# A change to a kernel

A Trainium2 kernel in raw Bass. Each change is traced through the code before it is run; then its result is given, and at the end why.

## The inputs

From the reference program:

~~~python
kernel_name = 'mk_vit_tower_cls_d2_tok_img768_r4_66144b'
~~~

The reference program's inputs, by name, type and shape:

~~~text
x: float32 [32, 3, 64, 64]
cls_tok: float32 [1, 1, 192]
L0_tok_W: float32 [192, 768]
L0_tok_b: float32 [192]
L0_attn_w_qkv: float32 [192, 576]
L0_attn_b_qkv: float32 [576]
L0_attn_w_l: float32 [12, 12]
L0_attn_b_l: float32 [12]
L0_attn_w_w: float32 [12, 12]
L0_attn_b_w: float32 [12]
L0_attn_w_proj: float32 [192, 192]
L0_attn_b_proj: float32 [192]
L0_ffn_norm_scale: float32 [192]
L0_ffn_gate_w: float32 [16, 192]
L0_ffn_gate_b: float32 [16]
L0_ffn_mlp1_w: float32 [16, 768, 192]
L0_ffn_mlp1_b: float32 [16, 768]
L0_ffn_mlp2_w: float32 [16, 192, 384]
L0_ffn_mlp2_b: float32 [16, 192]
L1_attn_Wb: float32 [192, 192]
L1_attn_bb: float32 [192]
L1_attn_Wd: float32 [192, 1]
L1_attn_bd: float32 [1]
L1_attn_Wi: float32 [192, 192]
L1_attn_bi: float32 [192]
L1_attn_gamma: float32 [192]
L1_attn_beta: float32 [192]
L1_ffn_router_w: float32 [192, 8]
L1_ffn_wi: float32 [8, 192, 768]
L1_ffn_wo: float32 [8, 768, 192]
~~~

## The kernel

This version passes the check below. Parts that the changes do not touch are left out, as marked.

~~~python
import math
from contextlib import ExitStack
import concourse.bass as bass
from concourse import mybir
F32 = mybir.dt.float32
F32R = mybir.dt.float32r
BF16 = mybir.dt.bfloat16
I32 = mybir.dt.int32
ALU = mybir.AluOpType
ACT = mybir.ActivationFunctionType
AX_X = mybir.AxisListType.X
IMAGES, PATCHES, DIM = 32, 16, 192
SEQ = PATCHES + 1
TOKENS = IMAGES * SEQ
IMG_TILE = 7
TILE = IMG_TILE * SEQ
NTILES = -(-IMAGES // IMG_TILE)
TILE_IMGS = [min(IMG_TILE, IMAGES - IMG_TILE * i) for i in range(NTILES)]
ROWS = [n * SEQ for n in TILE_IMGS]
HALF = TOKENS // 2
PAD_A = IMAGES // 2 - 2 * IMG_TILE
PAD_B = IMG_TILE - PAD_A
KA, KB = 128, DIM - 128
PIX = 768
PIXC = PIX // 128
# ... lines 26 to 29 left out
E0, F0, TOPK = 16, 384, 4
E1, F1 = 8, 768
# ... lines 32 to 34 left out
C0, C1 = F0 // 128, F1 // 128
W1C = 768
W2C0, W2C1 = C0 * DIM, C1 * DIM
# ... lines 38 to 53 left out
PK2, PK2_COLS = layout([
    ("scale", DIM), ("gb", E0), ("b1", E0 * 6), ("ball", 7), ("gamma", DIM), ("beta", DIM), ("sel", NBLK),
    ("wall_a", 7 * NBLK), ("gate_a", E0), ("rout_a", E1), ("wall_b", 7 * NBLK), ("gate_b", E0), ("rout_b", E1)])
COMB_HL, COMB_EXACT = 80, 96
COMB_ROWS = COMB_EXACT + E0
SPLIT2 = 2 * (7 * NBLK + E0 + E1)
RW, RW_COLS = layout([
    ("ones", 128), ("bv", DIM), ("bw", HEADS * SEQ), ("b2", DIM)])
def build(nc, xp, tokw, rows, pk1, pk2, w0, w1, out):
    ctx = ExitStack()
    with ctx:
# ... lines 65 to 86 left out
        gl = sb("gl", [128, NTILES, E0])
# ... lines 88 to 90 left out
        gexp = sb("gexp", [128, NTILES, E0])
        top8 = sb("top8", [128, NTILES, 8])
        tops = sb("tops", [128, NTILES, 8])
        rest = sb("rest", [128, NTILES, E0])
        same = [sb("same", [128, NTILES, E1])]
        count = sb("count", [128, NTILES])
        comb = sb("comb", [128, NTILES, E0])
# ... lines 98 to 116 left out
        b1x = sb("b1x", [128, E0 * 6])
        xs = sb("xs", [128, 2, TOKENS], F32R)
        xa_lo = sb("xa_lo", [128, TOKENS], F32R)
        xa_hi, xb_hl = xs[:, 0, :], xs[:, 1, :]
        p2_hl = sb("p2_hl", [128, 2, SPLIT2], F32R)
        p2_hi, p2_lo = p2_hl[:, 0, :], p2_hl[:, 1, :]
        raw1 = [sb(f"raw1_{k}", [128, 2 * W1C]) for k in range(2)]
        raw2 = [sb(f"raw2_{k}", [128, W2C1]) for k in range(2)]
        w1_hi = [sb(f"w1_hi{k}", [128, 2 * W1C], F32R) for k in range(2)]
        w1_lo = [sb(f"w1_lo{k}", [128, 2 * W1C], F32R) for k in range(2)]
# ... lines 127 to 173 left out
        hid_hi = [sb(f"hid_hi{k}", [128, C0, TOKENS], F32R, stack=late) for k in range(2)]
        hid_lo = [sb(f"hid_lo{k}", [128, C0, TOKENS], F32R, stack=late) for k in range(2)]
        w2_hi = [sb(f"w2_hi{k}", [128, 2 * W2C1], F32R, stack=late) for k in range(2)]
        lin = [sb("lin0", [128, C0, TOKENS], stack=late)]
        gact = [sb("gact0", [128, C0, TOKENS], stack=late)]
        comb_bc = sb("comb_bc", [128, E0, TOKENS], stack=late)
        comb_t = sb("comb_t", [E0, TOKENS], stack=late)
        comb_hl = sb("comb_hl", [COMB_HL, TOKENS], F32R, stack=late)
        lin.append(sb("lin1", [128, C0, TOKENS], stack=late))
        gact.append(sb("gact1", [128, C0, TOKENS], stack=late))
# ... lines 184 to 195 left out
        comb_dram = nc.dram_tensor("comb_dram", (E0, TOKENS), F32).ap()
        ps = ctx.enter_context(nc.psum_tensor("ps", [128, 8, 512], F32))
# ... lines 198 to 203 left out
        def p2_parts(name):
            (a, n), (b, _) = PK2[name + "_a"], PK2[name + "_b"]
            o = PK2["wall_a"][0]
            return [t[:, c - o:c - o + n] for t in (p2_hi, p2_lo) for c in (a, b)]
# ... lines 208 to 210 left out
        def tile_cols(i):
            return slice(TILE * i, TILE * i + ROWS[i])
# ... lines 213 to 217 left out
        tr = [dict(mm=sem(f"tr{k}_mm"), act=sem(f"tr{k}_act"), dve=sem(f"tr{k}_dve")) for k in range(5)]
# ... lines 219 to 225 left out
        wq_split, p2_split, v_out, qkv_in, bv_in = (sem(n) for n in ("wq_split", "p2_split", "v_out", "qkv_in", "bv_in"))
        wq_low = sem("wq_low")
        rt = [dict(mm=sem(f"rt{k}_mm"), shift=sem(f"rt{k}_shift"), exp=sem(f"rt{k}_exp")) for k in range(2)]
# ... lines 229 to 233 left out
        moe = [dict(raw1=[sem(f"m{k}_raw1_{j}") for j in range(2)], raw2=[sem(f"m{k}_raw2_{j}") for j in range(2)],
                    **{n: sem(f"m{k}_{n}") for n in names})
               for k, names in enumerate((
                   ("w1_hi", "w1_lo", "w2_hi", "w2_lo", "up", "gact", "lin", "scaled", "clamp", "aval", "hid_hi", "hid_lo", "down"),
                   ("w1_hi", "w1_lo", "w2_hi", "w2_lo", "up", "hid_hi", "hid_lo", "down", "y_act", "y_dve")))]
# ... lines 239 to 249 left out
        shift4, habs_ready = sem("shift4"), sem("habs_ready")
        stored = sem("stored")
        SORT_BANKS = ((0, 1, 2), (3, 4, 5))
        COUNT_BANK, PLACE_BANK = 3, 7
        UP_BANKS = (0, 1, 2, 6)
        Y_BANKS = ((4, 5), (3, 7))
        ROWS_IN = 16 * (2 + COMB_HL // E0)
        FINAL_BANKS = (0, 1, 2, 6, 3)
        ACC_BANKS = (0, 1, 2, 3)
        OUT_BANKS = (4, 5, 6, 7, 0)
        QUARTERS = (0, 2, 1, 3)
        CLEARED = 14
        EMBED_FIRST = 3
        SCORE_BANKS = (0, 6, 7, 0)
        VALUE_BANKS = (1, 2, 3, 4, 5)
        MIXED_BANKS = (1, 2, 3, 4)
# ... lines 266 to 272 stand in the diff
        WQ_PARTS = (slice(0, DIM), slice(DIM, 2 * DIM), slice(2 * DIM, 3 * DIM))
        wq_raw = pk1_sb[:, QKV_AT].rearrange("p (c n) -> p c n", c=2)
        GATE_MAX = LIMIT / (1.0 + math.exp(-1.702 * LIMIT))
        LAYERS = [
            dict(E=E0, C=C0, W2=W2C0, dram=w0, s=moe[0]),
            dict(E=E1, C=C1, W2=W2C1, dram=w1, s=moe[1]),
        ]
        def periods(eng, n_experts, period, ahead=2):
            period(0, 0, 0, 0, True, True)
# ... lines 282 to 290 left out
        def _(sp):
# ... lines 292 to 294 left out
            for i in range(1, NTILES):
                cols = slice(PIXC * TILE * i, PIXC * (TILE * i + ROWS[i]))
                sp.dma_start(xp_sb[:, cols], xp[:, cols]).then_inc(xp_in[i], 16)
            sp.dma_start(pk1_sb[:, QKV_AT.start:QKV_TAIL.start], pk1[:, QKV_AT.start:QKV_TAIL.start]).then_inc(qkv_in, 16)
            for half in (slice(0, KB), slice(KB, 128)):
                sp.dma_start(pk1_sb[half, QKV_TAIL], pk1[0:KB, QKV_TAIL]).then_inc(qkv_in, 16)
# ... lines 301 to 303 left out
            for at in range(0, COMB_HL, E0):
                sp.dma_start(b2_raw[at:at + E0, :], rows[:, RW["b2"][0]:RW["b2"][0] + DIM]).then_inc(rows_in, 16)
# ... lines 306 to 308 left out
            for half in (slice(0, KB), slice(KB, 128)):
                sp.dma_start(pk2_sb[half, SPLIT2_TAIL], pk2[0:KB, SPLIT2_TAIL]).then_inc(pk2_in, 16)
# ... lines 311 to 317 left out
            for n, layer in enumerate(LAYERS):
                s = layer["s"]
                for k in range(2):
                    if n:
                        sp.wait_ge(LAYERS[0]["s"]["w1_hi"], 2 * (E0 - 1 + k))
                        sp.wait_ge(LAYERS[0]["s"]["w1_lo"], 2 * (E0 - 1 + k))
                    load1(layer, layer["dram"], k, k)
                    if n:
                        sp.wait_ge(LAYERS[0]["s"]["w2_hi"], E0 - 1 + k)
                        sp.wait_ge(LAYERS[0]["s"]["w2_lo"], 2 * (E0 - 1 + k))
                    load2(layer, layer["dram"], k, k)
                if n == 0:
                    with sp.Fori(0, E0 // 2 - 1) as i:
                        for k in range(2):
                            sp.wait_ge(s["w1_hi"], 4 * i + 2 * k + 2)
                            sp.wait_ge(s["w1_lo"], 4 * i + 2 * k + 2)
# ... lines 334 to 337 left out
            for b in range(2, BLOCKS):
# ... lines 339 to 342 left out
                sp.wait_ge(s["w1_hi"], 2 * b - 2)
                sp.wait_ge(s["w1_lo"], 2 * b - 2)
# ... lines 345 to 350 left out
        def _(act):
# ... lines 352 to 361 left out
            def high_turned(k, i):
                act.wait_ge(tr[k]["mm"], i + 1)
                act.activation(xs[:, :, tile_cols(i)], ps[:, TURN_BANKS[k][i], 0:256].rearrange("p (c t) -> p c t", c=2)
                               [:, :, 0:ROWS[i]], ACT.Copy).then_inc(tr[k]["act"], 1)
            def split_w1(layer, e, k, pair, reused):
                s = layer["s"]
                act.wait_ge(s["raw1"][k], 16 * pair + 16)
                if reused:
                    act.wait_ge(s["up"], 6 * e - 6)
                for a in (0, W1C):
                    act.activation(w1_hi[k][:, a:a + W1C], raw1[k][:, a:a + W1C], ACT.Copy).then_inc(s["w1_hi"], 1)
# ... lines 373 to 418 left out
            def attended_out(i):
                act.wait_ge(tr[1]["mm"], i + 1)
                act.activation(xt[:, :, tile_cols(i)], ps[:, ATTEND_BANKS[i], 0:256].rearrange("p (c t) -> p c t", c=2)
                               [:, :, 0:ROWS[i]], ACT.Copy).then_inc(tr[1]["act"], 1)
            act.wait_ge(pk2_in, 48)
            act.activation(p2_hi, pk2_sb[:, PK2["wall_a"][0]:PK2_COLS], ACT.Copy).then_inc(p2_split, 1)
# ... lines 425 to 474 left out
            for i, r in enumerate(ROWS):
                act.activation(xn[0:r, i, :], h[0:r, i, 0:DIM], ACT.Identity, scale=rstd[0:r, i:i + 1], bias=xn_off[0:r, i:i + 1])\
                   .then_inc(ln[1]["xn"], 1)
            def exps(k, E):
                act.wait_ge(rt[k]["shift"], 1)
                act.activation((comb if k else gexp)[:, :, 0:E], gexp[:, :, 0:E], ACT.Exp).then_inc(rt[k]["exp"], 1)
            def period0(p, k, pair, age, has_up, has_next):
                layer, s = LAYERS[0], moe[0]
                def gated(c):
                    act.wait_ge(s["up"], 6 * p + 2 * c + 1)
                    if age > 1:
                        act.wait_ge(s["aval"], C0 * p - 2 * C0 + c + 1)
                    act.activation(gact[k][:, c, :].rearrange("p (a b) -> p a b", a=2), ps[:, 4:6, 0:HALF],
                                   ACT.Gelu_apprx_sigmoid, bias=b1x[:, bass.ds(6 * p + c, 1)]).then_inc(s["gact"], 1)
                def linear(c, e, b):
                    act.wait_ge(s["up"], 6 * e + 2 * c + 2)
                    if age > 1:
                        act.wait_ge(s["hid_lo"], C0 * p - 2 * C0 + (c + 1 if c < 2 else 1))
                    act.activation(lin[b][:, c, :].rearrange("p (a b) -> p a b", a=2), ps[:, 6:8, 0:HALF],
                                   ACT.Identity, bias=b1x[:, bass.ds(6 * e + 3 + c, 1)]).then_inc(s["lin"], 1)
                def high(c, e, b, old):
                    act.wait_ge(s["aval"], C0 * e + c + 1)
                    if old:
                        act.wait_ge(s["down"], 6 * e - 6 + 2 * c + 2)
                    act.activation(hid_hi[0][:, c, :], lin[b][:, c, :], ACT.Copy).then_inc(s["hid_hi"], 1)
                def split_w1_half(a):
                    n = moe[0 if has_next else 1]
                    act.wait_ge(n["raw1"][1 - k], 16 * (pair + k) + 16 if has_next else 16)
                    act.wait_ge(s["up"], 6 * p)
                    act.activation(w1_hi[1 - k][:, a:a + W1C], raw1[1 - k][:, a:a + W1C], ACT.Copy).then_inc(n["w1_hi"], 1)
                def split_w2_whole():
                    act.wait_ge(s["raw2"][k], 16 * pair + 16)
                    if age > 1:
                        act.wait_ge(s["down"], 6 * p - 6)
                    act.activation(w2_hi[k][:, 0:2 * W2C0].rearrange("p (c d) -> p c d", c=C0)[:, :, 0:DIM],
                                   raw2[k][:, 0:W2C0].rearrange("p (c d) -> p c d", d=DIM), ACT.Copy).then_inc(s["w2_hi"], 1)
                if age == 0:
# ... lines 512 to 519 left out
                if age == 1:
# ... lines 521 to 549 left out
            exps(0, E0)
            periods(act, E0, period0, 1)
            for hh in range(2):
                act.wait_ge(moe[0]["down"], 6 * E0 - 1 + hh)
                act.activation(acc[:, 0, hh * HALF:(hh + 1) * HALF], ps[:, ACC_BANKS[hh], 0:HALF], ACT.Copy).then_inc(acc_ready, 1)
# ... lines 555 to 582 left out
            def wall_out(func, dst, n, half):
                bank, a = 2 * (n // 2) + half, 64 * (n % 2)
                act.wait_ge(wall_mm, bank // 2 + 1)
                return act.activation(dst, ps[a:a + 64, bank, 0:HALF], func, bias=p2("ball")[a:a + 64, n:n + 1])
# ... lines 587 to 600 left out
            for hh in range(2):
                wall_out(ACT.Sigmoid, dec[64 * hh:64 * hh + 64, :], 3, hh).then_inc(dec_ready, 1)
# ... lines 603 to 608 left out
            for hh in range(2):
                for c in range(2):
                    bank, a, o = 4 + hh, 64 * c, 64 * hh
                    act.wait_ge(wall_mm, bank // 2 + 1)
                    act.activation(rmat[o:o + 64, :, c, 3, :].rearrange("p t b -> p b t"),
                                   ps[a:a + 64, bank, 0:HALF].rearrange(halves, t=SEQ), ACT.Identity,
                                   bias=p2("ball")[a:a + 64, 4 + c:5 + c]).then_inc(inj_ready, 1)
            act.wait_ge(wall_mm, 4)
            for hh in range(2):
                act.activation(rmat[64 * hh:64 * hh + 64, :, 2, 3, :].rearrange("p t b -> p b t"),
                               ps[0:64, 6 + hh, 0:HALF].rearrange(halves, t=SEQ), ACT.Identity,
# ... lines 620 to 645 left out
            for i, r in enumerate(ROWS):
# ... lines 647 to 655 left out
            def split_w2_half(b, n):
                s, k, c = moe[1], b % 2, slice(3 * n, 3 * n + 3)
                act.wait_ge(s["raw2"][k], 16 * (b // 2) + 16)
                if b > 1:
                    act.wait_ge(s["down"], C1 * b - C1)
# ... lines 661 to 667 left out
            def relu(b, j):
                s, n = moe[1], C1 * b + j
                act.wait_ge(s["up"], n + 1)
                if b > 1 and j == 0:
                    act.wait_ge(s["down"], C1 * b - C1)
                act.activation(hid_hi[b % 2][:].rearrange("p c t -> p (c t)")[:, j * HALF:(j + 1) * HALF],
                               ps[:, UP_BANKS[n % 4], 0:HALF], ACT.Relu).then_inc(s["hid_hi"], 1)
            def split_w1_half(b, n):
                s, k, a = moe[1], b % 2, n * W1C
                act.wait_ge(s["raw1"][k], 16 * (b // 2) + 16)
                act.wait_ge(s["up"], C1 * b - C1)
                act.activation(w1_hi[k][:, a:a + W1C], raw1[k][:, a:a + W1C], ACT.Copy).then_inc(s["w1_hi"], 1)
            def y_out(b):
                s = moe[1]
                to = 0 if b == 0 else act.value_load(offs[0:1, b:b + 1], min_val=0, max_val=TOKENS)
                act.wait_ge(s["down"], C1 * b + C1)
                if b:
                    act.wait_ge(s["y_act"], b)
                act.activation(ysrt[:, 0, bass.ds(to, HALF)], ps[:, Y_BANKS[b % 2][0], 0:HALF], ACT.Copy).then_inc(s["y_act"], 1)
# ... lines 687 to 708 left out
        def _(pool):
# ... lines 710 to 733 left out
            pool.wait_ge(ln[0]["xn"], NTILES)
            for i, r in enumerate(ROWS):
                pool.tensor_tensor(h[0:r, i, 0:DIM], h[0:r, i, 0:DIM], p1("bp", r), ALU.add).then_inc(hb_ready, 1)
            pool.wait_ge(ct_ready, 8)
            pool.dma_start(comb_dram[:, :], comb_t[:]).then_inc(comb_out, 16)
            pool.wait_ge(comb_out, 16)
            for n, (a, b) in enumerate(((1, 2), (2, 4), (4, E0))):
                pool.dma_start(comb_bc[:, a:b, :], comb_dram[a:b, :].rearrange("e t -> (e t)").partition_broadcast(128)
# ... lines 742 to 747 stand in the diff
                pool.tensor_tensor(h[0:r, i, 0:DIM], h[0:r, i, 0:DIM], xn[0:r, i, :], ALU.add).then_inc(hx_ready, 1)
                pool.wait_ge(hx_ready, NTILES + 1 + i)
                pool.tensor_tensor(h[0:r, i, 0:DIM], h[0:r, i, 0:DIM], p2("beta", r), ALU.add).then_inc(base2_ready, 1)
            for chain in range(2):
                pool.wait_ge(scan_step[chain], 2 * SEQ - 2)
            pool.memset(xsrt[:, :, TOKENS:].bitcast(F32), 0.0).then_inc(cleared, 1)
            pool.wait_ge(row_ready, 2)
            for i, r in enumerate(ROWS):
# ... lines 756 to 762 left out
            for c, m in enumerate(SORTED):
# ... lines 764 to 767 left out
        def _(dve):
            own = [0]
            def mark(ins):
                own[0] += 1
                ins.then_inc(dve_step, 1)
            def then(ins):
                mark(ins)
# ... lines 775 to 786 left out
            def low_turned(k, i):
                r, bank, cols = ROWS[i], TURN_BANKS[k][i], tile_cols(i)
                dve.wait_ge(tr[k]["act"], i + 1)
                dve.tensor_tensor(xa_lo[:, cols], ps[:, bank, 0:r], xs[:, 0, cols].bitcast(F32), ALU.subtract)\
                   .then_inc(tr[k]["dve"], 1)
                dve.tensor_tensor(xs[KB:128, 1, cols], ps[0:KB, bank, 128:128 + r], xs[0:KB, 1, cols].bitcast(F32),
                                  ALU.subtract).then_inc(tr[k]["dve"], 1)
# ... lines 794 to 805 left out
                    low_turned(t, i)
            def router():
                s, E, top = rt[0], E0, TOPK
                g, x, c = gl[:], gexp[:], comb[:]
                over = [128, NTILES, E]
                def each(v):
                    return v.unsqueeze(2).to_broadcast(over)
                def normalize(v):
                    then(dve.tensor_reduce(gsum[:], v, AX_X, ALU.add))
                    then(dve.reciprocal(grec[:], gsum[:]))
                def logits():
                    dve.wait_ge(s["mm"], NTILES)
                    bank = ps[:, 3, 0:NTILES * 2 * E].rearrange("p (t a e) -> p t a e", a=2, e=E)
                    for tiles, m in ((slice(0, 4), TILE), (slice(4, 5), ROWS[4])):
                        mark(dve.tensor_reduce(gl[0:m, tiles, :], bank[0:m, tiles].rearrange("p t a e -> p t e a"), AX_X, ALU.add))
                    dve.wait_ge(dve_step, own[0])
                    then(dve.tensor_tensor(g, g, p2("gb").unsqueeze(1).to_broadcast(over), ALU.add))
                    then(dve.tensor_reduce(gmax[:], g, AX_X, ALU.max))
                    dve.tensor_tensor(x, g, each(gmax[:]), ALU.subtract).then_inc(s["shift"], 1)
                def largest():
                    mark(dve.memset(top8[:, :, top:8], 3.0e38))
                    for i in range(NTILES):
                        mark(dve.max(tops[:, i, :], g[:, i, :]))
                    dve.wait_ge(dve_step, own[0])
                    then(dve.tensor_copy(top8[:, :, 0:top], tops[:, :, 0:top]))
                    for i in range(NTILES):
                        mark(dve.match_replace(rest[:, i, :], top8[:, i, :], g[:, i, :], -3.0e38))
                def weights():
                    dve.wait_ge(s["exp"], 1)
                    dve.wait_ge(dve_step, own[0])
                    then(dve.scalar_tensor_tensor(c, rest[:], -1.0e38, x, ALU.is_le, ALU.mult))
                    normalize(c)
                    exact = comb_parts[:, :, COMB_EXACT:COMB_ROWS].bitcast(F32)
                    then(dve.tensor_tensor(exact, c, each(grec[:]), ALU.mult))
                    mark(dve.tensor_copy(comb_parts[:, :, 0:E0], exact))
                    mark(dve.tensor_copy(comb_parts[:, :, 64:64 + E0], exact))
                    dve.wait_ge(dve_step, own[0])
                    dve.tensor_tensor(comb_parts[:, :, 32:32 + E0], exact, comb_parts[:, :, 0:E0].bitcast(F32), ALU.subtract)\
                       .then_inc(comb_ready, 1)
                return logits, largest, weights
            mark(dve.memset(ps[KB:128, 0:7, 128:256], 0.0))
            dve.memset(prob[96:128], 1.0).then_inc(cleared, 1)
            dve.wait_ge(cleared, CLEARED)
            def embedded(i):
                r = ROWS[i]
                dve.wait_ge(tok_mm, i + 1)
                then(dve.tensor_tensor(h[0:r, i, 0:DIM], ps[0:r, i, 0:DIM], tokw_sb[0:r, PIXC, :], ALU.add))
            def low_wq(n):
                at = WQ_PARTS[n]
                dve.wait_ge(wq_split, n + 1)
                dve.tensor_tensor(wq_lo[:, :, at], wq_raw[:, :, at], wq_hi[:, :, at].bitcast(F32), ALU.subtract).then_inc(wq_low, 1)
            layer_norm(0, 0, h, embedded, lambda n: low_wq(n) if n < 2 else None)
# ... lines 858 to 878 left out
            def low_w1_first(e, n):
                s, a = moe[0], n * W1C
                dve.wait_ge(s["w1_hi"], 2 * e + n + 1)
                dve.tensor_tensor(w1_lo[e][:, a:a + W1C], raw1[e][:, a:a + W1C], w1_hi[e][:, a:a + W1C].bitcast(F32),
                                  ALU.subtract).then_inc(s["w1_lo"], 1)
# ... lines 884 to 928 left out
            dve.wait_ge(p2_split, 1)
            dve.tensor_tensor(p2_lo, pk2_sb[:, PK2["wall_a"][0]:PK2_COLS], p2_hi.bitcast(F32), ALU.subtract)\
               .then_inc(p2_split, 1)
# ... lines 932 to 964 left out
            dve.tensor_copy(b1v[:, :, 0:C0], p2b[:, :, 0:C0]).then_inc(b1_ready, 1)
            dve.tensor_scalar(b1v[:, :, C0:6], p2b[:, :, C0:6], 1.0, None, ALU.add).then_inc(b1_ready, 1)
# ... lines 967 to 978 left out
            def combine_out():
                dve.wait_ge(ct_mm, NTILES)
                for a, b, to in ((0, COMB_HL, comb_hl), (COMB_EXACT, COMB_ROWS, comb_t)):
                    dve.tensor_copy(to[:, 0:4 * TILE].rearrange("p (t c) -> p t c", t=4),
                                    ps[a:b, 0, :].rearrange("p (t c) -> p t c", t=4)[:, :, 0:TILE]).then_inc(ct_ready, 1)
                    dve.tensor_copy(to[:, 4 * TILE:TOKENS], ps[a:b, 1, 0:ROWS[4]]).then_inc(ct_ready, 1)
            def period0(p, k, pair, age, has_up, has_next):
                s = moe[0]
                def scaled(c, e, b, first=False):
                    dve.wait_ge(s["gact"], C0 * e + c + 1)
# ... lines 989 to 995 left out
                def clamp(c, e, b):
                    dve.wait_ge(s["lin"], C0 * e + c + 1)
                    dve.tensor_scalar(lin[b][:, c, :], lin[b][:, c, :], 1.0 + LIMIT, 1.0 - LIMIT, ALU.min, ALU.max)\
                       .then_inc(s["clamp"], 1)
                def value(c, e, b):
                    dve.wait_ge(s["scaled"], C0 * e + c + 1)
                    dve.wait_ge(s["clamp"], C0 * e + c + 1)
                    dve.tensor_tensor(lin[b][:, c, :], gact[b][:, c, :], lin[b][:, c, :], ALU.mult).then_inc(s["aval"], 1)
                def low(c, e, b, old):
                    dve.wait_ge(s["hid_hi"], C0 * e + c + 1)
                    if old:
                        dve.wait_ge(s["down"], 6 * e - 6 + 2 * c + 2)
                    dve.tensor_tensor(hid_lo[0][:, c, :], lin[b][:, c, :], hid_hi[0][:, c, :].bitcast(F32), ALU.subtract)\
                       .then_inc(s["hid_lo"], 1)
                def low_w1_half(n):
# ... lines 1011 to 1013 left out
                    dve.wait_ge(s["up"], 6 * p)
                    dve.wait_ge(s["w1_hi"], 2 * p + 2 + n + 1)
                    dve.tensor_tensor(w1_lo[1 - k][:, a:a + W1C], raw1[1 - k][:, a:a + W1C],
                                      w1_hi[1 - k][:, a:a + W1C].bitcast(F32), ALU.subtract).then_inc(s["w1_lo"], 1)
                def low_w2_whole(e, b):
                    parts = w2_hi[b][:, 0:2 * W2C0].rearrange("p (c d) -> p c d", c=C0)
# ... lines 1020 to 1025 left out
                if age == 0:
# ... lines 1027 to 1039 left out
                if age == 1:
                    dve.wait_ge(comb_in[0], 16)
                if age == 2:
# ... lines 1043 to 1054 left out
                low(2, p - 1, 1 - k, age > 1)
# ... lines 1056 to 1064 left out
            periods(dve, E0, period0, 1)
            for hh in range(2):
                dve.wait_ge(moe[0]["down"], 6 * E0 - 1 + hh)
                dve.tensor_copy(acc[:, 1, hh * HALF:(hh + 1) * HALF], ps[:, ACC_BANKS[2 + hh], 0:HALF]).then_inc(acc_tail, 1)
# ... lines 1069 to 1095 left out
            def low_w1_of(b, n):
                s, a = moe[1], n * W1C
                dve.wait_ge(s["w1_hi"], 2 * b + n + 1)
                dve.tensor_tensor(w1_lo[b][:, a:a + W1C], raw1[b][:, a:a + W1C], w1_hi[b][:, a:a + W1C].bitcast(F32),
                                  ALU.subtract).then_inc(s["w1_lo"], 1)
            low_w1_of(0, 0)
            low_w1_of(0, 1)
            mark(dve.memset(hs[:, 0:PAD_A], 0.0))
            mark(dve.memset(hs[:, PAD_A + IMAGES // 2:], 0.0))
            def bvec_out(c):
                bank, a = 2 * (c // 2) + 1, 64 * (c % 2)
                dve.wait_ge(wall_mm, bank // 2 + 1)
                dve.tensor_scalar(bvec[64:128, c, :], ps[a:a + 64, bank, 0:HALF], p2("ball")[a:a + 64, c:c + 1], None, ALU.add)\
                   .then_inc(nsq_ready, 1)
            def crossed(n, c, d, sign):
                mark(dve.scalar_tensor_tensor(cross[:, n, :], bvec[:, c, :], sign, bvec[:, d, :], ALU.mult, ALU.mult))
# ... lines 1112 to 1118 left out
            mark(dve.tensor_tensor(nsq[:], bsq[:, 2, :], bsq[:, 1, :], ALU.add))
# ... lines 1120 to 1137 left out
            mark(dve.scalar_tensor_tensor(f_sq[:], sinc[:], 0.5, g_of[:], ALU.mult, ALU.mult))
            then(dve.scalar_tensor_tensor(cos_a[:], sin_h[:], -2.0, sin_h[:], ALU.mult, ALU.mult))
            mark(dve.scalar_tensor_tensor(cos_a[:], cos_a[:], 1.0, dec[:], ALU.add, ALU.mult))
# ... lines 1141 to 1143 left out
            mark(dve.tensor_tensor(fcross[:], cross[:], f_sq[:].unsqueeze(1).to_broadcast(by), ALU.mult))
# ... lines 1145 to 1217 left out
            for i, r in enumerate(ROWS):
                dve.wait_ge(cat_hi, i + 1)
                for to, of in ((slice(DIM, DIM + KB), slice(KA, DIM)), (slice(DIM + KB, 2 * DIM), slice(0, KA))):
                    dve.tensor_tensor(xcat[0:r, i, to], xn[0:r, i, of], xcat[0:r, i, of].bitcast(F32), ALU.subtract)\
# ... lines 1222 to 1225 left out
            dve.wait_ge(rt[1]["mm"], NTILES)
            bank = ps[:, 6, 0:NTILES * 2 * E1].rearrange("p (t a e) -> p t a e", a=2, e=E1)
            mark(dve.tensor_reduce(gl[0:TILE, 0:4, 0:E1], bank[0:TILE, 0:4].rearrange("p t a e -> p t e a"), AX_X, ALU.add))
            then(dve.tensor_reduce(gl[0:ROWS[4], 4:5, 0:E1], bank[0:ROWS[4], 4:5].rearrange("p t a e -> p t e a"), AX_X, ALU.add))
            then(dve.tensor_reduce(gmax[:], g, AX_X, ALU.max))
            dve.tensor_tensor(x, g, gmax[:].unsqueeze(2).to_broadcast(each), ALU.subtract).then_inc(rt[1]["shift"], 1)
            dve.wait_ge(rt[1]["shift"], 1)
# ... lines 1233 to 1242 left out
            for half in range(2):
                for i, r in enumerate(ROWS):
                    cols = slice(half * HALF, (half + 1) * HALF)
                    dve.tensor_scalar(pick[0:r, i, cols], at_row[0:r, cols], place[0:r, i:i + 1], None, ALU.is_equal)\
# ... lines 1247 to 1253 left out
            def low_w2_half(b, n):
                s, k, c = moe[1], b % 2, slice(3 * n, 3 * n + 3)
# ... lines 1256 to 1267 left out
            def overflow():
                dve.wait_ge(offs_ready, 2)
                more, by, to, which = (over[:, n, :] for n in range(4))
# ... lines 1271 to 1273 left out
                then(dve.scalar_tensor_tensor(to, more, float(HALF), by, ALU.is_gt, ALU.mult))
                then(dve.scalar_tensor_tensor(which, more, float(HALF), at_row[0:1, 0:E1], ALU.is_gt, ALU.mult))
                then(dve.tensor_reduce(more[:, 0:1], to, AX_X, ALU.add))
# ... lines 1277 to 1279 left out
            def probability():
                dve.wait_ge(rt[1]["exp"], 1)
                then(dve.tensor_reduce(gsum[:], comb[:, :, 0:E1], AX_X, ALU.add))
                dve.reciprocal(h[:, :, DIM], gsum[:]).then_inc(row_ready, 1)
            def low(b, j):
                s, n, k = moe[1], C1 * b + j, b % 2
                cols = slice(j * HALF, (j + 1) * HALF)
                dve.wait_ge(s["hid_hi"], n + 1)
                if b > 1 and j == 0:
                    dve.wait_ge(s["down"], C1 * b - C1)
                dve.scalar_tensor_tensor(hid_lo[k][:].rearrange("p c t -> p (c t)")[:, cols], ps[:, UP_BANKS[n % 4], 0:HALF], 0.0,
                                         hid_hi[k][:].rearrange("p c t -> p (c t)")[:, cols].bitcast(F32), ALU.max, ALU.subtract)\
                   .then_inc(s["hid_lo"], 1)
            def y_out(b):
                s = moe[1]
                to = 0 if b == 0 else dve.value_load(offs[0:1, b:b + 1], min_val=0, max_val=TOKENS)
                dve.wait_ge(s["down"], C1 * b + C1)
                if b:
                    dve.wait_ge(s["y_dve"], b)
                dve.tensor_copy(ysrt[:, 1, bass.ds(to, HALF)], ps[:, Y_BANKS[b % 2][1], 0:HALF]).then_inc(s["y_dve"], 1)
            def low_w1_half(b, n):
                s, k, a = moe[1], b % 2, n * W1C
                dve.wait_ge(s["up"], C1 * b - C1)
                dve.wait_ge(s["w1_hi"], 2 * b + n + 1)
                dve.tensor_tensor(w1_lo[k][:, a:a + W1C], raw1[k][:, a:a + W1C], w1_hi[k][:, a:a + W1C].bitcast(F32),
                                  ALU.subtract).then_inc(s["w1_lo"], 1)
# ... lines 1306 to 1331 left out
            for c, m in enumerate(SORTED):
# ... lines 1333 to 1336 left out
        def _(pe):
            def turned(k, src, i):
                r, b = ROWS[i], TURN_BANKS[k][i]
                pe.transpose(ps[:, b, 0:r], src[0:r, i, 0:128], ident[0:r, 0:r])
                pe.transpose(ps[0:KB, b, 128:128 + r], src[0:r, i, 128:DIM], ident[0:r, 0:r]).then_inc(tr[k]["mm"], 1)
# ... lines 1342 to 1344 left out
            def x_split(k):
                pe.wait_ge(tr[k]["act"], NTILES)
                pe.wait_ge(tr[k]["dve"], 2 * NTILES)
            def group(dst, pairs):
                for n, (a, b) in enumerate(pairs):
                    ins = pe.matmul(dst, a, b, start=(n == 0), stop=(n == len(pairs) - 1), skip_group_check=True)
                return ins
            def embed(i):
# ... lines 1353 to 1357 left out
                for c in range(PIXC):
                    if i == 0 and c == EMBED_FIRST:
                        pe.wait_ge(xp_in[0], 32)
                    ins = pe.matmul(ps[0:r, i, 0:DIM], xp_sb[:, a + c * r:a + (c + 1) * r], tokw_sb[:, c, :], start=(c == 0),
                                    stop=(c == PIXC - 1), skip_group_check=True)
# ... lines 1363 to 1375 left out
            def products(hi_a, hi_b, lo_a, lo_b):
                return [(hi_a, xa_hi), (hi_b, xb_hl), (hi_a, xa_lo), (lo_a, xa_hi), (lo_b, xb_hl)]
            def by_halves(dsts, parts):
                for n, (w, x) in enumerate(parts):
                    for hh in range(2):
                        ins = pe.matmul(dsts[hh], w, x[:, hh * HALF:(hh + 1) * HALF], start=(n == 0), stop=(n == len(parts) - 1),
                                        skip_group_check=True)
                return ins
            def query_key(n, hh):
                w0_ = (n % 2) * DIM + (n // 2) * HD
                w = slice(w0_, w0_ + HD)
                return group(ps[0:HD, 2 * n + hh, 0:HALF], [(p, x[:, hh * HALF:(hh + 1) * HALF]) for p, x in products(
                    wq_hi[:, 0, w], wq_hi[:, 1, w], wq_lo[:, 0, w], wq_lo[:, 1, w])])
            pe.wait_ge(tr[0]["act"], 3)
            pe.wait_ge(tr[0]["dve"], 6)
# ... lines 1391 to 1393 left out
            x_split(0)
# ... lines 1395 to 1400 left out
            def value_part(j):
                i, n = j // 5, j % 5
                r, w = ROWS[i], slice(2 * DIM, 3 * DIM)
# ... lines 1404 to 1407 left out
                ins = pe.matmul(ps[0:r, VALUE_BANKS[i], 0:DIM], x[:, tile_cols(i)], v, start=(n == 0), stop=(n == 4),
                                skip_group_check=True)
                if n == 4:
                    ins.then_inc(v_mm, 1)
            def score(n, b):
# ... lines 1413 to 1419 left out
                ins = pe.matmul(ps[0:HROWS, SCORE_BANKS[n], b * SEQ:(b + 1) * SEQ], qd[0:HD, hf, img, :],
                                k_sb[0:HD, hf, img * SEQ:(img + 1) * SEQ], start=True, stop=True, skip_group_check=True)
                if b == IMAGES // 2 - 1:
                    ins.then_inc(sc_mm, 1)
            def mix_part(n, j):
                gh, ih = QUARTERS[n] // 2, QUARTERS[n] % 2
                hf, cols = j % 2, slice(HALF // 2 * (j // 2), HALF // 2 * (j // 2 + 1))
# ... lines 1427 to 1430 left out
                ins = pe.matmul(ps[0:HROWS, MIXED_BANKS[n], cols], lmix[0:HROWS, hf, gh * HG:(gh + 1) * HG].rearrange("p g n -> p (g n)"),
                                sco[0:HROWS, 2 * hf + ih, cols], start=(hf == 0), stop=(hf == 1), skip_group_check=True)
# ... lines 1433 to 1453 left out
            def mix(i):
# ... lines 1455 to 1457 left out
                for hf, K in ((0, HROWS + 1), (1, HROWS)):
                    both = prob[0:K, 2 * hf:2 * hf + 2, :].rearrange("p a b -> p (a b)")
                    pairs.append((both[:, tile_cols(i)], wmix[0:K, hf].rearrange("p g n -> p (g n)")))
                group(ps[0:r, HEADS_BANKS[i], 0:HEADS * SEQ], pairs).then_inc(mix_mm, 1)
            def attend(i):
# ... lines 1463 to 1467 left out
                for q in range(HEADS // 2):
                    at, c = 32 * (q % 4), 128 * (q // 4)
                    ins = group(ps[at:at + 32, ATTEND_BANKS[i], c:c + r],
                                [(v_pad[0:r, i, g, :], abd[i][0:r, g, 0:r]) for g in (2 * q, 2 * q + 1)])
                ins.then_inc(tr[1]["mm"], 1)
            def project(i):
                r = ROWS[i]
                pe.wait_ge(tr[1]["act"], i + 1)
                group(ps[0:r, PROJ_BANKS[i], 0:DIM], [
                    (xt[0:KA, 0, tile_cols(i)], p1("wp_a")),
                    (xt[0:KB, 1, tile_cols(i)], p1("wp_b", KB))]).then_inc(proj_mm, 1)
            def rms_turned(i):
                pe.wait_ge(t_ready, i + 1)
                turned(2, xw, i)
# ... lines 1482 to 1489 left out
            attend(0)
            mix(3)
            mix(4)
            attend(1)
            project(0)
            attend(2)
            project(1)
            attend(3)
# ... lines 1498 to 1526 stand in the diff
                by_halves([ps[:, 4 + 2 * (j % 2) + hh, 0:HALF] for hh in range(2)], w1_products(w1_hi[k], w1_lo[k], col))\
                    .then_inc(s["up"], 1)
            def down0(e, k, j, last):
                s, c, hh = moe[0], j // 2, j % 2
                cols = slice(hh * HALF, (hh + 1) * HALF)
                w = w2_hi[k][:, c * 2 * DIM:(c + 1) * 2 * DIM]
                main, tail, low = w[:, 0:128], w[:, 128:256], w[:, 256:384]
                end = last and c == C0 - 1
                hi, lo = hid_hi[0][:, c, cols], hid_lo[0][:, c, cols]
                pe.wait_ge(s["w2_hi"], e + 1)
                pe.wait_ge(s["hid_hi"], C0 * e + c + 1)
                pe.matmul(ps[:, ACC_BANKS[hh], 0:HALF], main, hi, start=False, stop=False, skip_group_check=True)
                pe.wait_ge(s["w2_lo"], 2 * e + 2)
                pe.matmul(ps[:, ACC_BANKS[hh], 0:HALF], low, hi, start=False, stop=False, skip_group_check=True)
                pe.matmul(ps[:, ACC_BANKS[2 + hh], 0:HALF], tail, hi, start=False, stop=False, skip_group_check=True)
                pe.wait_ge(s["hid_lo"], C0 * e + c + 1)
                pe.matmul(ps[:, ACC_BANKS[hh], 0:HALF], main, lo, start=False, stop=end, skip_group_check=True)
                pe.matmul(ps[:, ACC_BANKS[2 + hh], 0:HALF], tail, lo, start=False, stop=end, skip_group_check=True)\
                  .then_inc(s["down"], 1)
            def combine_rows():
                pe.wait_ge(comb_ready, 1)
                for i, r in enumerate(ROWS):
                    b, c = (0, 128 * i) if i < 4 else (1, 0)
                    pe.transpose(ps[0:COMB_ROWS, b, c:c + r], comb_parts[0:r, i, :].bitcast(F32), ident[0:r, 0:r]).then_inc(ct_mm, 1)
            def broadcast_first():
                pe.wait_ge(ct_ready, 6)
                for hh in range(2):
                    ins = pe.matmul(ps[:, 2 + hh, 0:HALF], first_hl[:], comb_hl[:, hh * HALF:(hh + 1) * HALF], start=True,
                                    stop=True, skip_group_check=True)
                ins.then_inc(bc_mm, 1)
            def bias_sums(n):
                for hh in range(2):
                    pe.matmul(ps[:, ACC_BANKS[2 * n + hh], 0:HALF], b2_hl[:, 128 * n:128 * n + 128],
                              comb_hl[:, hh * HALF:(hh + 1) * HALF], start=True, stop=False, skip_group_check=True)
            def period0(p, k, pair, age, has_up, has_next):
                s = moe[0]
                if has_up:
                    pe.wait_ge(s["w1_hi"], 2 * p + 2)
                    pe.wait_ge(s["w1_lo"], 2 * p + 2)
                for j in range(6):
                    if has_up:
                        up0(p, k, j, age)
                    if age > 1:
                        down0(p - 1, 1 - k, j, not has_up)
                    if age == 0 and j == 4:
                        combine_rows()
                    if age == 1 and j == 0:
                        broadcast_first()
                if age == 1:
                    pe.wait_ge(ct_ready, 8)
                    bias_sums(0)
                    pe.wait_ge(s["scaled"], C0)
# ... lines 1579 to 1584 stand in the diff
                pe.matmul(ps[0:r, OUT_BANKS[i], 0:DIM], ident[0:r, 0:r], h[0:r, i, 0:DIM], start=True, stop=False,
                          skip_group_check=True)
            def summed_turned(i):
                at = ps[0:ROWS[i], OUT_BANKS[i], :]
                pe.wait_ge(acc_ready, 1 if i < 2 else 2)
                pe.wait_ge(acc_tail, 1 if i < 2 else 2)
                pe.matmul(at[:, 0:KA], acc[:, 0, tile_cols(i)], ident[:], start=False, stop=False, skip_group_check=True)
                pe.matmul(at[:, KA:DIM], acc[:, 1, tile_cols(i)], p2("sel"), start=False, stop=True, skip_group_check=True)\
                  .then_inc(ot_mm, 1)
# ... lines 1594 to 1597 left out
            pe.wait_ge(moe[0]["gact"], C0 * E0)
            pe.wait_ge(moe[0]["lin"], C0 * E0)
# ... lines 1600 to 1614 left out
            x_split(3)
            hi_a, hi_b, lo_a, lo_b = p2_parts("wall")
            for n in range(4):
                w = slice(2 * n * NBLK, min(2 * n + 2, 7) * NBLK)
                dsts = [ps[0:128, 2 * n + hh, 0:HALF] if n < 3 else ps[0:64, 6 + hh, 0:HALF] for hh in range(2)]
# ... lines 1620 to 1625 left out
            def states_turned(i):
                r, a, b = ROWS[i], tile_cols(i).start, tile_cols(i).stop
                for c in range(3):
                    to = ps[0:r, i, c:DIM:3]
                    if b <= HALF:
                        ins = pe.transpose(to, of_token[0:64, at0 + a:at0 + b, c], ident[0:64, 0:64])
                    elif a >= HALF:
                        ins = pe.transpose(to, of_token[64:128, at0 + a - HALF:at0 + b - HALF, c], ident[64:128, 64:128])
                    else:
                        ins = pe.matmul(to, of_token[0:64, at0 + a:at0 + b, c], ident[0:64, 0:64], start=(c == 0), stop=False,
                                        skip_group_check=True)
                if a < HALF < b:
                    ins.then_inc(ht_first, 1)
                    pe.wait_ge(ht_first, 1)
                    for c in range(3):
                        ins = pe.matmul(ps[0:r, i, c:DIM:3], of_token[64:128, at0 + a - HALF:at0 + b - HALF, c],
                                        ident[64:128, 64:128], start=False, stop=(c == 2), skip_group_check=True)
                ins.then_inc(ht_mm, 1)
            states_turned(0)
            states_turned(1)
            states_turned(2)
            norm_turned(4, 4, 0)
            states_turned(3)
            norm_turned(4, 4, 1)
            states_turned(4)
# ... lines 1651 to 1657 stand in the diff
            pe.matmul(ps[0:slots, COUNT_BANK, 0:128], flat, all_ones[0:TILE, :], start=True, stop=True, skip_group_check=True)\
              .then_inc(count_mm, 1)
            pe.matmul(ps[0:128, PLACE_BANK, 0:slots], later[0:TILE, :], flat, start=True, stop=False, skip_group_check=True)
            pe.wait_ge(count_out, 1)
            pe.matmul(ps[0:128, PLACE_BANK, 0:slots], counts[:], later[0:slots, 0:slots], start=False, stop=True,
                      skip_group_check=True).then_inc(place_mm, 1)
            def sort(half):
                for i, r in enumerate(ROWS):
# ... lines 1666 to 1668 left out
                    for c in range(3):
                        ins = pe.matmul(ps[:, SORT_BANKS[half][c], 0:HALF], xcat[0:r, i, 128 * c:128 * c + 128],
                                        pick[0:r, i, half * HALF:(half + 1) * HALF], start=(i == 0), stop=(i == NTILES - 1),
                                        skip_group_check=True)
# ... lines 1673 to 1675 left out
            def up1(b, j, at):
                s, n, k = moe[1], C1 * b + j, b % 2
                x = [xsrt[:, c, at] for c in range(3)]
                hi, lo = w1_hi[k], w1_lo[k]
                pa, pb = slice(j * 128, j * 128 + 128), slice(W1C + j * 128, W1C + j * 128 + 128)
                if n >= 4:
                    pe.wait_ge(s["hid_lo"], n - 3)
                group(ps[:, UP_BANKS[n % 4], 0:HALF], [(hi[:, pa], x[0]), (hi[:, pb], x[1]), (hi[:, pa], x[2]), (lo[:, pa], x[0]),
                                                       (lo[:, pb], x[1])]).then_inc(s["up"], 1)
            def down1(b, c):
                s, k = moe[1], b % 2
# ... lines 1687 to 1697 left out
                pe.matmul(main_at, main, hi, start=begin, stop=False, skip_group_check=True)
                pe.matmul(main_at, low, hi, start=False, stop=False, skip_group_check=True)
                pe.matmul(tail_at, tail, hi, start=begin, stop=False, skip_group_check=True)
                pe.wait_ge(s["hid_lo"], C1 * b + c + 1)
                pe.matmul(main_at, main, lo, start=False, stop=end, skip_group_check=True)
                pe.matmul(tail_at, tail, lo, start=False, stop=end, skip_group_check=True).then_inc(s["down"], 1)
# ... lines 1704 to 1706 left out
            window = slice(0, HALF)
            for p in range(BLOCKS + 1):
# ... lines 1709 to 1711 left out
                if p < BLOCKS:
                    pe.wait_ge(moe[1]["w1_hi"], 2 * p + 2)
                    pe.wait_ge(moe[1]["w1_lo"], 2 * p + 2)
                for j in range(C1):
# ... lines 1716 to 1719 left out
                    if j == 3 and p < BLOCKS - 1:
                        pe.wait_ge(offs_ready, 3 if p == BLOCKS - 2 else 2)
                        to = pe.value_load(offs[0:1, p + 1:p + 2], min_val=0, max_val=TOKENS)
                window = bass.ds(to, HALF)
            pe.wait_ge(moe[1]["y_act"], BLOCKS)
            pe.wait_ge(moe[1]["y_dve"], BLOCKS)
            for c, m in enumerate(SORTED):
                cols = slice(128 * c, 128 * c + m)
                pe.transpose(ps[0:m, FINAL_BANKS[c], 0:128], ysrt[:, 0, cols], ident[:])
                pe.matmul(ps[0:m, FINAL_BANKS[c], 128:DIM], ysrt[:, 1, cols], p2("sel"), start=True, stop=True, skip_group_check=True)\
                  .then_inc(ot_mm, 1)
def lay_out(a):
    import numpy as np
    def ab(w):
        second = np.zeros((128, w.shape[1]), w.dtype)
        second[0:KB] = w[KA:DIM]
# ... lines 1736 to 1738 left out
    def pack(where, cols, parts, n=128):
        out = np.zeros((n, cols), np.float32)
# ... lines 1741 to 1745 left out
    cols = np.zeros((PIX, IMAGES, SEQ), x.dtype)
    cols[:, :, 1:] = x
    cols = cols.reshape(PIXC, 128, TOKENS).transpose(1, 0, 2)
    xp = np.concatenate([cols[:, :, TILE * i:TILE * i + r].reshape(128, PIXC * r) for i, r in enumerate(ROWS)], axis=1)
# ... lines 1750 to 1778 left out
    b1 = a["L0_ffn_mlp1_b"].reshape(E0, F0, 2).transpose(0, 2, 1).reshape(E0 * 6, 128).T
    pk2 = pack(PK2, PK2_COLS, {
        "scale": every_row(a["L0_ffn_norm_scale"]), "gamma": every_row(a["L1_attn_gamma"]), "beta": every_row(a["L1_attn_beta"]),
        "gate_a": gate_a, "gate_b": gate_b, "gb": np.broadcast_to(a["L0_ffn_gate_b"], (128, E0)), "b1": b1,
# ... lines 1783 to 1785 left out
    def expert_blocks(first, second):
        E, C = first.shape[0], second.shape[1] // 128
        tail = first[:, KA:DIM]
        second = second.reshape(E, C, 128, DIM).transpose(0, 2, 1, 3).reshape(E, 128, C * DIM)
        return np.concatenate([first[:, 0:KA], np.concatenate([tail, tail], axis=1), second], axis=2)
    m1 = a["L0_ffn_mlp1_w"].reshape(E0, F0, 2, DIM).transpose(0, 3, 2, 1).reshape(E0, DIM, 2 * F0)
# ... lines 1792 to 1808 left out
~~~

## The check

Each version is built for the chip and then run in the instruction-level simulator with its race detector on. The run must end, and the outputs must be finite and agree with the reference within bounds. A version can fail by a data race, a semaphore race, a deadlock, NaN or inf, wrong values, a read of memory that it has not written, or a refusal by the build. The simulator fills memory that was never written with NaN and refuses most reads of bytes that still belong to an earlier tile.

## Change 1, to the kernel above

~~~diff
--- before.py
+++ after.py
@@ -266,7 +266,7 @@
         HEADS_BANKS = (5, 6, 7, 3, 4)
         ATTEND_BANKS = (0, 1, 2, 3, 4)
         PROJ_BANKS = (5, 6, 7, 0, 1)
-        TURN_BANKS = {0: (0, 1, 2, 3, 4), 2: (2, 3, 4, 5, 6), 3: (1, 2, 3, 4, 5), 4: (5, 6, 7, 0, 1)}
+        TURN_BANKS = {0: (0, 1, 2, 3, 4), 2: (2, 3, 4, 5, 7), 3: (1, 2, 3, 4, 5), 4: (5, 6, 7, 0, 1)}
         QKV_AT = slice(PK1["wqkv_a"][0], PK1["wqkv_b"][0] + 3 * DIM)
         QKV_TAIL = slice(PK1["wqkv_b"][0], QKV_AT.stop)
         SPLIT2_TAIL = slice(PK2["wall_b"][0], PK2_COLS)
@@ -742,6 +742,7 @@
                                .rearrange("p (e t) -> p e t", t=TOKENS)).then_inc(comb_in[n], 16)
             pool.wait_ge(ln[1]["xn"], NTILES)
             for i, r in enumerate(ROWS):
+                pool.wait_ge(moe[0]["down"], 6 * (2 * i + 3))
                 pool.tensor_tensor(h[0:r, i, 0:DIM], h[0:r, i, 0:DIM], xn[0:r, i, :], ALU.add).then_inc(hx_ready, 1)
             pool.wait_ge(ln[2]["xn"], 2 * NTILES)
             for i, r in enumerate(ROWS):
@@ -1498,29 +1499,36 @@
             project(2)
             attend(4)
             project(3)
-            rms_turned(0)
-            project(4)
-            for i in range(1, NTILES):
-                rms_turned(i)
-            x_split(2)
-            pe.wait_ge(p2_split, 2)
-            def route(name, n, bank, done):
+            def gate(i):
+                pe.wait_ge(tr[2]["act"], i + 1)
+                pe.wait_ge(tr[2]["dve"], 2 * i + 2)
+                if i == 0:
+                    pe.wait_ge(p2_split, 2)
+                route("gate", E0, 3, rt[0]["mm"], i)
+            def route(name, n, bank, done, i):
                 at_a, at_b = (PK2[name + part][0] - PK2["wall_a"][0] for part in ("_a", "_b"))
                 both_a, both_b = (p2_hl[:, :, a:a + n] for a in (at_a, at_b))
-                for i, r in enumerate(ROWS):
-                    to, cols = ps[0:r, bank, 2 * n * i:2 * n * i + 2 * n], tile_cols(i)
-                    pe.matmul(to.rearrange("p (a n) -> p a n", a=2), xa_hi[:, cols], both_a, start=True, stop=False,
-                              skip_group_check=True)
-                    pe.matmul(to.rearrange("p (a n) -> p a n", a=2), xb_hl[:, cols], both_b, start=False, stop=False,
-                              skip_group_check=True)
-                    pe.matmul(to[:, 0:n], xa_lo[:, cols], p2_hi[:, at_a:at_a + n], start=False, stop=True, skip_group_check=True)\
-                      .then_inc(done, 1)
-            route("gate", E0, 3, rt[0]["mm"])
+                r = ROWS[i]
+                to, cols = ps[0:r, bank, 2 * n * i:2 * n * i + 2 * n], tile_cols(i)
+                pe.matmul(to.rearrange("p (a n) -> p a n", a=2), xa_hi[:, cols], both_a, start=True, stop=False,
+                          skip_group_check=True)
+                pe.matmul(to.rearrange("p (a n) -> p a n", a=2), xb_hl[:, cols], both_b, start=False, stop=False,
+                          skip_group_check=True)
+                pe.matmul(to[:, 0:n], xa_lo[:, cols], p2_hi[:, at_a:at_a + n], start=False, stop=True, skip_group_check=True)\
+                  .then_inc(done, 1)
             def w1_products(hi, lo, col):
                 a, b = slice(col, col + 128), slice(W1C + col, W1C + col + 128)
                 return products(hi[:, a], hi[:, b], lo[:, a], lo[:, b])
+            def open_half(j, hh):
+                col = (j // 2 + C0 * (j % 2)) * 128
+                cols = slice(hh * HALF, (hh + 1) * HALF)
+                return group(ps[:, 4 + 2 * (j % 2) + hh, 0:HALF],
+                             [(w, x[:, cols]) for w, x in w1_products(w1_hi[0], w1_lo[0], col)])
             def up0(p, k, j, age):
                 s = moe[0]
+                if age == 0 and j < 2:
+                    open_half(j, 1).then_inc(s["up"], 1)
+                    return
                 if age or j > 1:
                     pe.wait_ge(s["lin" if j % 2 else "gact"], C0 * p + j // 2)
                 col = (j // 2 + C0 * (j % 2)) * 128
@@ -1579,6 +1587,21 @@
                     bias_sums(1)
                     for j in range(6):
                         down0(p - 1, 1 - k, j, False)
+            rms_turned(0)
+            project(4)
+            rms_turned(1)
+            rms_turned(2)
+            rms_turned(3)
+            gate(0)
+            rms_turned(4)
+            gate(1)
+            gate(2)
+            pe.wait_ge(moe[0]["w1_hi"], 2)
+            pe.wait_ge(moe[0]["w1_lo"], 2)
+            open_half(0, 0)
+            open_half(1, 0)
+            gate(3)
+            gate(4)
             periods(pe, E0, period0, 1)
             def residual(i):
                 r = ROWS[i]
@@ -1651,7 +1674,8 @@
             for i in range(2, NTILES):
                 norm_turned(4, 4, i)
             x_split(4)
-            route("rout", E1, 6, rt[1]["mm"])
+            for i in range(NTILES):
+                route("rout", E1, 6, rt[1]["mm"], i)
             slots = E1 * NTILES
             flat = hot[0:TILE].rearrange("p e t -> p (e t)")
             pe.wait_ge(hot_ready, 1)
~~~

### Trace

1. The diff in order.
- `TURN_BANKS[2]`: tile 4 of the RMS turn moves from PSUM bank 6 to bank 7.
- Pool: before each `h += xn`, a new wait on `moe[0]["down"]` for 6*(2i+3), that is 18, 30, 42, 54, 66.
- PE: `x_split(2)` and the block calling `route("gate", ...)` are replaced by `gate(i)`, with waits act i+1, dve 2i+2, and p2_split 2 for i = 0. `route` now does one tile.
- PE: `open_half(j, hh)` writes one bank of 4+2*(j%2)+hh. `up0` at age 0, j < 2 does only hh = 1.
- PE: a new order: rms_turned 0, project 4, rms_turned 1 to 3, gate 0, rms_turned 4, gates 1 and 2, w1 waits, two half products, gates 3 and 4.
- PE: the second router calls `route` five times, after the unchanged `x_split(4)`.

2. Pool wait. `down` rises by one per `down0` call, six per expert, 96 over 16 experts, so 66 is reachable. Does the expert loop need anything Pool issues after this wait? `comb_out` and the three `comb_in` DMAs are all issued before it. What follows in Pool's printed lines is `hx_ready`, `base2_ready` and the memset of `xsrt`, used after the experts. `residual`, which reads `h`, follows `periods(pe, ...)`. No cycle shows.

3. Half products, columns. HALF = 272 tokens. Tiles 0 to 2 cover 3*119 = 357 columns, so `open_half(., 0)` needs tiles 0, 1 and 2. Before it `gate(2)` waits `tr[2]["act"]` 3 and `tr[2]["dve"]` 6. `low_turned` gives two dve increments per tile, one for `xa_lo` and one for `xs[KB:128, 1, cols]`. The columns are complete. The hh = 1 halves run after `gate(4)`, which waits 5 and 10.

4. Half products, banks. j = 0, hh = 0 writes bank 4, where `rms_turned(2)` put tile 2; the waits 3 and 6 mean both readers have finished there. j = 1 writes bank 6, which the RMS turn no longer uses: this explains the move to 7. Its former content is `project(1)`, needed to form tile 1 before that tile is turned. Banks 5 and 7 (hh = 1) hold tiles 3 and 4 and are free after gate 4. `up` still rises once per j, after both halves in PE order, so ACT's `gated`, which reads `ps[:, 4:6, 0:HALF]` at `up` 6p+1, gets both.

5. w1 waits. `w1_hi` 2 and `w1_lo` 2 are now waited for before gates 3 and 4, while DVE's `logits` waits `s["mm"]` for 5. If DVE formed expert 0's low part only after `logits`, this would be a cycle. `low_w1_first` is defined well before the router's use, but its calls are left out. No cycle can be shown.

6. Gate bank. Does bank 3 still hold a turned tile when gate 0 writes? `TURN_BANKS[2][1]` is 3, so `rms_turned(1)` puts tile 1 there. ACT reads `ps[:, 3, 0:256]` up to each tile's width, and DVE reads columns 0:119 and 128:247. `gate(0)` writes bank 3, columns 0 to 31, after waiting only act 1 and dve 2, which cover tile 0. The removed `x_split(2)` used to wait 5 and 10. The remaining candidate is `t_ready` 4, waited for by `rms_turned(3)`: if DVE's low part of tile 1 precedes the producer of the fourth tile, it also covers ACT's read, since `low_turned` waits act 2. The producer and its order are left out. By the PSUM page of the Trainium skill, a TensorE write with an engine read in one bank and quadrant collides, even at disjoint columns. This is a possible race, not settled by printed lines.

7. The moved tile in bank 7. `turned(2, xw, 4)` has r = 4*17 = 68. It writes `ps[0:68... ]` nowhere: correction, its output partitions are the feature rows. The first transpose writes `ps[0:128, 7, 0:68]`, the second `ps[0:64, 7, 128:196]`. ACT then runs `high_turned`: `activation(xs[:, :, tile_cols(i)], ps[:, TURN_BANKS[k][i], 0:256]...[:, :, 0:ROWS[i]], ACT.Copy)`. That reads all 128 partitions at columns 0:68 and 128:196. Who wrote partitions 64 to 127 at columns 128:196 of bank 7?

8. In the passing version `dve.memset(ps[KB:128, 0:7, 128:256], 0.0)` does this for banks 0 to 6, exactly the union needed for turns 0 and 2 and the attended output. Slice 0:7 excludes bank 7, and the line is untouched. Turn 4 already uses bank 7, but after the experts, whose `up0` writes all 128 partitions, columns 0:272, of bank 7. Turn 2 tile 4 comes before the first such product: `open_half(1, 1)` runs after `gate(4)`.

9. Earlier writers of bank 7. `project(2)` (PROJ_BANKS[2] = 7) writes `ps[0:119, 7, 0:192]`. `mix(2)` (HEADS_BANKS[2] = 7) writes rows 0:r, at most 119, columns 0:HEADS*SEQ. `score` with SCORE_BANKS[2] = 7 writes rows 0:HROWS; HROWS is 102, and the ones row, the last of K = HROWS+1, lies within `prob[96:128]`. `query_key` writes rows 0:HD only. Thus partitions 119 to 127, columns 128:196, have no printed writer in bank 7 before ACT reads them. That is 9 partitions by 68 fp32 values.

10. Does the result survive? ACT copies the unwritten values into `xs[119:128, 1, cols]`, and `low_turned` then overwrites `xs[KB:128, 1, cols]` from rows 0:64. So the final operand may be sound, yet the ACT instruction itself reads bytes never written, NaN in the simulator. The copy needs the zeroing that the memset gives other banks. Other memsets counted in CLEARED = 14 are partly left out; none printed touches bank 7.

11. The second router. `x_split(4)` still precedes it and bank 6 and column offsets 2*n*i are the same, so the five calls match the old loop. `gate` calls `route`, defined after it, but the call happens later, in the same function scope.

12. Weighing. The bank 7 read occurs on every schedule unless a left-out line wrote those nine partitions. The bank 3 overlap comes sooner but depends on an unseen DVE order. The forecast is a read of never-written PSUM by ACT in `high_turned(2, 4)`, with the bank 3 race next in likelihood.

Verdict before the run: it reads memory that it has not written, or goes out of bounds (chance of passing: 13 in 100).

### Result

The version failed with a data race.

~~~text
PsumBankConflict: PSUM bank conflict (core 0): PE WRITE(ps) and the earlier Activation READ(ps) both use PSUM bank 3, partitions 0-31, and nothing orders them: the earlier instruction is Activation instruction #73 and engine PE is only synchronized with Activation instructions through #72.
Prior Instruction I-325 : ACT Activation wait:S[tr2_mm]>=2 out=[dt.float32r@xs_set+119:[[1088, 128], [544, 2], [1, 119]]] in=[dt.float32@ps_set+1536:[[4096, 128], [128, 2], [1, 119]], 0, 1, 0] func=ActivationFunctionType.Copy  update:S[tr2_act]++1
Current Instruction I-3052 :  PE Matmult wait:S[p2_split]>=2 out=[dt.float32@ps_set+1536:[[4096, 119], [1, 32]]] in=[dt.float32r@p2_hl_set+448:[[1888, 128], [944, 2], [1, 16]], dt.float32r@xs_set:[[1088, 128], [1, 119]]] start_tensor_calc=True stop_tensor_calc=False tile_size=(128, 128) tile_position=(0, 0) 
~~~

## Trying a fix

Step 6: PE's bank 3 Matmult is `gate(0)`; Activation #73, waiting `tr2_mm` 2, reads turned tile 1, while PE at `gate(0)` is only synchronized through #72. It needs act 2 and dve 4. Steps 7 to 9 name bank 7's missing zeros, likely hidden by this stop, so both are mended.

~~~diff
--- before.py
+++ after.py
@@ -845,5 +845,5 @@
                        .then_inc(comb_ready, 1)
                 return logits, largest, weights
-            mark(dve.memset(ps[KB:128, 0:7, 128:256], 0.0))
+            mark(dve.memset(ps[KB:128, 0:8, 128:256], 0.0))
             dve.memset(prob[96:128], 1.0).then_inc(cleared, 1)
             dve.wait_ge(cleared, CLEARED)
@@ -1501,6 +1501,6 @@
             project(3)
             def gate(i):
-                pe.wait_ge(tr[2]["act"], i + 1)
-                pe.wait_ge(tr[2]["dve"], 2 * i + 2)
+                pe.wait_ge(tr[2]["act"], max(i, 1) + 1)
+                pe.wait_ge(tr[2]["dve"], 2 * max(i, 1) + 2)
                 if i == 0:
                     pe.wait_ge(p2_split, 2)
~~~

Both readers of tile 1 in bank 3 now finish before `gate(0)` writes, and `rms_turned(1)` is already issued, so no cycle appears. The memset now covers bank 7 before its turn. The counts of `cleared` and `dve_step` stay the same. What remains open is a left-out early user of bank 7 and the order of `low_w1_first` against `logits`; both look likely to hold. Chance of passing: 82 in 100.

The patched version passed the check.

The run confirms the two stronger waits in `gate(0)`: the conflict is gone and no deadlock came with them, though the patched version was not run on a chip. This cures the race by the missing order. Given up is the overlap of `gate(0)` with the copy and split of tile 1. The same waits could stand just before the `gate(0)` call. The wider memset was not tested alone, so its need, a guess at left-out lines, is not proven.

## Why change 1 failed

Accesses of two engines to one PSUM bank and quadrant need an order between them; the message names the bank, the partitions and the missing order. By the Trainium skill's PSUM page this holds even where the columns differ. Before the change `x_split(2)` gave it, by waiting for all five tiles in both counts before the router's first matmul.

On a chip (not run) an overlap raises `PSUM_COLLISION`, and columns 0 to 31 are the very bytes of tile 1; the intervening turns may hide it by timing, without guaranteeing it.

The trace in hindsight. Step 6 found the exact pair, then left it "a possible race, not settled by printed lines", and step 12 ranked it below bank 7. Step 6 supposed that `t_ready` 4 might stand for ACT's read of tile 1. No printed line gives that order, and the message denies it. Step 6 also said that `gate(0)` waits "only act 1 and dve 2" and took `t_ready` 4 as the one remaining candidate: `gate(0)` waits for `p2_split` 2 as well, as step 1 lists, and the message shows that this wait gave no order either. The producer of `t_ready` is left out, so the printed lines show the missing direct wait but do not settle what `t_ready` 4 covers. Step 12's words that the overlap "depends on an unseen DVE order" rest on the same supposition; step 12 rightly noted that the overlap comes sooner.

The second fault, steps 7 to 10, is likely real but was not shown by a run: the message stops before it, and the patched version already carries the wider memset. The arithmetic of 9 partitions by 68 values holds on the printed writers.

To carry over. When a wait for all tiles is split into per-tile waits, check the output bank against every tile still held in PSUM: a wait for tile i covers the banks of tiles 0 to i, not those of later tiles. Do not credit an unrelated semaphore with an order that no printed line gives.
